# Two-pass graph-attention kernel: shorter prologue and epilogue (weight folding, value scaling, block-interleaved aggregation, earlier verdict) and a new lower limit for accepting the fp16-split pass

A Trainium2 kernel in raw Bass, reviewed for correctness before it was run.

## The reference

~~~python
import numpy as np
import jax
import jax.numpy as jnp
def _softmax(x, axis=-1):
    return jax.nn.softmax(x, axis=axis)
def _gelu(x):
    return jax.nn.gelu(x, approximate=True)
def _silu(x):
    return jax.nn.silu(x)
def _sigmoid(x):
    return jax.nn.sigmoid(x)
def _layernorm(x, axis=-1, eps=1e-05):
    m = jnp.mean(x, axis=axis, keepdims=True)
    v = jnp.var(x, axis=axis, keepdims=True)
    return (x - m) / jnp.sqrt(v + eps)
def _scatter_add(tgt, idx, src, axis=0):
    return tgt.at[idx].add(src)
def _segment_sum(src, seg, n):
    return jax.ops.segment_sum(src, seg, n)
kernel_name = 'mk_adj_resnorm_d1_adj_r2_11e577'
def setup_inputs(seed: int=0):
    np.random.seed(seed)
    _w = jnp.asarray
    def _rec_inputs():
        import jax
        import jax.numpy as jnp
        _gk = jax.random.key(seed)
        x = -1.394e-06 + 0.9999 * jax.random.normal(jax.random.fold_in(_gk, 1), (8, 1024, 256), jnp.float32)
        _w = (1.0 + jnp.arange(1024, dtype=jnp.float32)) ** (-0.5)
        _w = _w / _w.mean()
        _pij = jnp.clip(0.00390625 * _w[:, None] * _w[None, :], 0.0, 1.0)
        _a = jax.random.uniform(jax.random.fold_in(_gk, 2), (8, 1024, 1024)) < _pij
        adj = _a.astype(jnp.int32)
        return (x, adj)
    x, adj = _rec_inputs()
    def _L0_gnn_setup():
        import jax, jax.numpy as jnp
        import numpy as np
        NEG_INF = -1000000000.0
        NEG_SLOPE = 0.2
        def gat_layer(x, mask, W, a_src, a_dst, bias, concat):
            B, N, _ = x.shape
            H, F = a_src.shape
            xl = (x @ W).reshape(B, N, H, F)
            asrc = jnp.einsum('bnhf,hf->bnh', xl, a_src)
            adst = jnp.einsum('bnhf,hf->bnh', xl, a_dst)
            e = jax.nn.leaky_relu(asrc[:, :, None, :] + adst[:, None, :, :], NEG_SLOPE)
            e = jnp.where(mask[..., None], e, NEG_INF)
            attn = jax.nn.softmax(e, axis=1)
            out = jnp.einsum('bsdh,bshf->bdhf', attn, xl)
            if concat:
                out = out.reshape(B, N, H * F)
            else:
                out = out.mean(axis=2)
            return out + bias
        key = jax.random.key(seed)
        ks = jax.random.split(key, 10)
        B, N, Din, Fh, H, Dout = (8, 512, 256, 128, 4, 256)
        s = 0.05
        return {'adj': jax.random.randint(ks[0], (B, N, N), 0, 2, dtype=jnp.int32), 'x': jax.random.normal(ks[1], (B, N, Din), dtype=jnp.float32), 'W1': jax.random.normal(ks[2], (Din, H * Fh), dtype=jnp.float32) * s, 'att_src1': jax.random.normal(ks[3], (H, Fh), dtype=jnp.float32) * s, 'att_dst1': jax.random.normal(ks[4], (H, Fh), dtype=jnp.float32) * s, 'b1': jax.random.normal(ks[5], (H * Fh,), dtype=jnp.float32) * s, 'W2': jax.random.normal(ks[6], (H * Fh, Dout), dtype=jnp.float32) * s, 'att_src2': jax.random.normal(ks[7], (1, Dout), dtype=jnp.float32) * s, 'att_dst2': jax.random.normal(ks[8], (1, Dout), dtype=jnp.float32) * s, 'b2': jax.random.normal(ks[9], (Dout,), dtype=jnp.float32) * s}
    _L0_gnn_all = _L0_gnn_setup()
    _L0_gnn_in = {k: v for k, v in _L0_gnn_all.items() if k in ('W1', 'att_src1', 'att_dst1', 'b1', 'W2', 'att_src2', 'att_dst2', 'b2')}
    del _L0_gnn_all
    return {'x': x, 'adj': adj, 'L0_gnn_W1': _L0_gnn_in['W1'], 'L0_gnn_att_src1': _L0_gnn_in['att_src1'], 'L0_gnn_att_dst1': _L0_gnn_in['att_dst1'], 'L0_gnn_b1': _L0_gnn_in['b1'], 'L0_gnn_W2': _L0_gnn_in['W2'], 'L0_gnn_att_src2': _L0_gnn_in['att_src2'], 'L0_gnn_att_dst2': _L0_gnn_in['att_dst2'], 'L0_gnn_b2': _L0_gnn_in['b2']}
def reference(x, adj, L0_gnn_W1, L0_gnn_att_src1, L0_gnn_att_dst1, L0_gnn_b1, L0_gnn_W2, L0_gnn_att_src2, L0_gnn_att_dst2, L0_gnn_b2):
    import jax
    import jax.numpy as jnp
    def _L0_gnn_ref(adj, x, W1, att_src1, att_dst1, b1, W2, att_src2, att_dst2, b2):
        import jax, jax.numpy as jnp
        import numpy as np
        NEG_INF = -1000000000.0
        NEG_SLOPE = 0.2
        def gat_layer(x, mask, W, a_src, a_dst, bias, concat):
            B, N, _ = x.shape
            H, F = a_src.shape
            xl = (x @ W).reshape(B, N, H, F)
            asrc = jnp.einsum('bnhf,hf->bnh', xl, a_src)
            adst = jnp.einsum('bnhf,hf->bnh', xl, a_dst)
            e = jax.nn.leaky_relu(asrc[:, :, None, :] + adst[:, None, :, :], NEG_SLOPE)
            e = jnp.where(mask[..., None], e, NEG_INF)
            attn = jax.nn.softmax(e, axis=1)
            out = jnp.einsum('bsdh,bshf->bdhf', attn, xl)
            if concat:
                out = out.reshape(B, N, H * F)
            else:
                out = out.mean(axis=2)
            return out + bias
        B, N, _ = adj.shape
        mask = (adj > 0) | jnp.eye(N, dtype=bool)[None]
        h = jax.nn.elu(gat_layer(x, mask, W1, att_src1, att_dst1, b1, concat=True))
        h = gat_layer(h, mask, W2, att_src2, att_dst2, b2, concat=False)
        return h
    x = _layernorm(x + _L0_gnn_ref(adj, x, L0_gnn_W1, L0_gnn_att_src1, L0_gnn_att_dst1, L0_gnn_b1, L0_gnn_W2, L0_gnn_att_src2, L0_gnn_att_dst2, L0_gnn_b2), axis=-1)
    return x
_drawn_inputs = setup_inputs
def setup_inputs(seed=0):
    import zlib
    import numpy as np
    out = dict(_drawn_inputs(seed))
    spreads = {}
    factors = {'L0_gnn_att_dst1': 3.422, 'L0_gnn_att_dst2': 5.377}
    for name, (base, spread) in spreads.items():
        noise = np.random.default_rng([zlib.crc32(name.encode()), seed]).standard_normal(out[name].shape)
        drawn = base * np.exp(spread * noise) if base else spread * noise
        out[name] = jnp.asarray(drawn.astype(out[name].dtype))
    for name, factor in factors.items():
        out[name] = (out[name] * factor).astype(out[name].dtype)
    return out
~~~

## The kernel before

This version passed the check below.

Parts that the change does not touch are left out, as marked.

~~~python
from contextlib import ExitStack
import concourse.bass as bass
from concourse import mybir
ALU = mybir.AluOpType
ACT = mybir.ActivationFunctionType
AX = mybir.AxisListType
F32 = mybir.dt.float32
F16 = mybir.dt.float16
I32 = mybir.dt.int32
U8 = mybir.dt.uint8
RMAX = bass.bass_isa.ReduceOp.max
P = 128
SLOPE = 0.2
GAP = 1.0 - SLOPE
RANGE = 86.0
SPLIT_RANGE = 7.0
SPLIT_SPREAD = 6.0
SPLIT_LARGE = 6e4
SPLIT_SMALL = 1e9
G_FLOOR = -0.85
HI_FACTOR = 1.0 - 2.0 ** -11 - 2.0 ** -20
VSCALE = 256.0
EPS = 1e-5
XR = 4
UNITS = 5
def build_gat(nc, x, adj, W1, att_src1, att_dst1, b1, W2, att_src2, att_dst2, b2, out):
    B, N, D = x.shape
    H, F = att_src1.shape
    HF = H * F
    T = N // P
    KC = D // P
    FC = HF // P
    VW = F + 2
    V2W = D + 2
    S1 = H * T
    SLOTS = UNITS * T
    NA = 2 * H
    GB = 4
    GROUPS = S1 // GB
    assert F == P and T == 8 and KC == 2
    htr_slot = [min(m + 3, S1 + 1) for m in range(S1)]
    elu_slot = [htr_slot[m + 3] + 1 for m in range(0, S1, 4)]
    L_PROJ1 = (9, 11, 12, 14, 15, 17, 18, 20)
    L_CHAIN1 = 21
    L_GROW1 = 27
    L_CHAIN2 = 0
    L_GROW2 = 7
    L_HIGH2 = 6
    L_LOW2 = 16
    L_P2 = 3 * T
    g1_rows = nc.dram_tensor("g1_rows", (H, N), F32).ap()
    g2_rows = nc.dram_tensor("g2_rows", (1, N), F32).ap()
    with ExitStack() as ctx:
        def sb(name, shape, dt=F32):
            return ctx.enter_context(nc.sbuf_tensor(name, shape, dt))
        def ps(name, shape, dt=F32):
            return ctx.enter_context(nc.psum_tensor(name, shape, dt))
        acc = [ps(f"acc{k}", [P, 512]) for k in range(4)]
        proj_ps = ps("proj_ps", [P, 512])
        xtr_ps = ps("xtr_ps", [P, 512])
# ... lines 61 to 72 left out
        mask = sb("mask", [P, 2, T, N], U8)
        mask2 = sb("mask2", [P, T, N], U8)
        p = sb("p", [P, 2, T, N])
        x_t = sb("x_t", [P, XR, D])
        xT = sb("xT", [P, 2, KC, P])
        raw1 = sb("raw1", [P, T, HF])
        raw2 = sb("raw2", [P, T, V2W])
        v1 = sb("v1", [P, T, H, VW])
        v2 = sb("v2", [P, T, V2W])
        v1s = v1[:].rearrange("p t h v -> p (t h v)").bitcast(F16).rearrange("p (t h k v) -> p t h k v", t=T, h=H, k=2)
        v2s = v2[:].rearrange("p t v -> p (t v)").bitcast(F16).rearrange("p (t k v) -> p t k v", t=T, k=2)
        p_pair = p[:].rearrange("p b t n -> p (b t n)").bitcast(F16).rearrange("p (b t n k) -> p b t n k", b=2, t=T, k=2)
        ab = sb("ab", [P, T, NA])
        amax = sb("amax", [P, H])
        A1 = sb("A1", [P, H])
        aC = sb("aC", [P, T, H])
        bC = sb("bC", [P, T, H])
        ug1 = sb("ug1", [P, 2, 2, H * T])
        exp1 = sb("exp1", [P, 2, H * T])
# ... lines 92 to 121 left out
        def one_pass(split, pass_ctx, semaphores):
            def sem(name):
                semaphores.append(nc.alloc_semaphore(f"{name}_{'split' if split else 'general'}"))
                return semaphores[-1]
            params1_loaded = sem("params1_loaded")
            params2_loaded = sem("params2_loaded")
# ... lines 128 to 204 left out
            def hold(engine, semaphore, value):
                engine.wait_ge(semaphore, value)
                engine.sem_inc(held, 1)
            reach = SPLIT_RANGE if split else RANGE
            def has(i):
                if isinstance(i, int):
                    return 0 <= i < B, i >= 1, i < B - 1
                return True, True, True
            def first(i, n):
                return isinstance(i, int) and i < n
            def proj1_slot(i, n):
                return (n + 2, n) if first(i, 0) else (L_PROJ1[n], L_PROJ1[n] - 2)
            def mask_slot(i, s):
                return s + 1 if first(i, 0) else L_PROJ1[s]
            def run(engine, body):
                body(-1, 1)
                body(0, 0)
                with engine.Fori(1, B - 2, 2) as i:
                    body(i, 1)
                    body(i + 1, 0)
                body(B - 1, 1)
                body(B, 0)
            def when_needed(engine, program):
                if split:
                    program()
                else:
# ... lines 231 to 235 left out
            def _(sp):
# ... lines 237 to 244 left out
                def load_G1(b, q):
                    sp.dma_start(G1[:, q % 2, :], g1_rows[q].partition_broadcast(P)).then_inc(G1_loaded[q % 2], 16)
                def load_residual(b, d, i):
                    hold(sp, out_stored[d % XR], 16 * (2 * b + d // XR + 1))
                    sp.dma_start(y[:, d % XR, :], x[b, d * P:(d + 1) * P, :]).then_inc(res_loaded[d % XR], 16)
                def store_y(b, d):
                    hold(sp, y_ready, b * T + d + 1)
                    sp.dma_start(out[b, d * P:(d + 1) * P, :], y[:, d % XR, :]).then_inc(out_stored[d % XR], 16)
                def body(i, par):
                    l1, l2, nxt = has(i)
                    for L in range(SLOTS + 2):
# ... lines 256 to 259 left out
                        if l1 and L == S1:
                            hold(sp, p1_ready, S1 * (i + 1))
                            if l2:
                                hold(sp, p2_ready, i * T)
                            sp.dma_start(mask2[:], mask[:, par, :, :]).then_inc(mask_copied, 16)
                        if nxt and L == 0 and not first(i, 0):
                            for s in range(2):
# ... lines 267 to 272 left out
                        if l2 and L == L_GROW2 + 2:
                            hold(sp, grow2_ready, i)
                            sp.dma_start(g2_rows.rearrange("a (t c) -> (a t) c", c=P), grow2[:]).then_inc(g2_stored, 16)
                            hold(sp, g2_stored, 16 * i)
                            sp.dma_start(G2[:], g2_rows[0].partition_broadcast(P)).then_inc(G2_loaded, 16)
                        if nxt and L == L_GROW1 + 1:
                            if l1:
# ... lines 280 to 295 left out
                def start():
# ... lines 297 to 302 left out
                    if split:
                        for dst, src in (
                            (w1[:], W1.rearrange("(c p) n -> p c n", p=P)),
                            (p[:, 0, 0, 0:HF], att_src1.rearrange("h f -> (h f)").partition_broadcast(P)),
                            (p[:, 0, 0, HF:2 * HF], att_dst1.rearrange("h f -> (h f)").partition_broadcast(P)),
                        ):
                            sp.dma_start(dst, src).then_inc(params1_loaded, 16)
                    for s in range(2):
                        load_adj(0, s, -1)
                    if split:
                        for dst, src in (
                            (w2[:, :, 0:D], W2.rearrange("(c p) n -> p c n", p=P)),
                            (p[:, 1, 0, 0:D], att_src2.rearrange("h f -> (h f)").partition_broadcast(P)),
                            (p[:, 1, 0, D:2 * D], att_dst2.rearrange("h f -> (h f)").partition_broadcast(P)),
                            (bias2[:], b2.partition_broadcast(P)),
                        ):
                            sp.dma_start(dst, src).then_inc(params2_loaded, 16)
                        sp.dma_start(bias1[:], b1.rearrange("(h f) -> f h", f=F),
                                     allow_slow_non_contiguous=True).then_inc(params2_loaded, 16)
                def program():
                    start()
                    run(sp, body)
                    for k in range(XR):
# ... lines 326 to 328 left out
            def _(pe):
                def transpose_x(b, n, i):
                    pe.wait_ge(x_loaded[n % XR], 16 * (2 * b + n // XR + 1))
                    if not first(i, 0) or n >= 1:
                        pe.wait_ge(xT_ready, b * T + n)
                    for c in range(KC):
                        last = nc.tensor.transpose(xtr_ps[:, c * P:(c + 1) * P], x_t[:, n % XR, c * P:(c + 1) * P], ident[:])
                    last.then_inc(xtr_done, 1)
                def project1(b, n, i):
                    pe.wait_ge(xT_ready, b * T + n + 1)
                    dst = acc[n % 4] if first(i, 0) else proj_ps
                    if first(i, 0):
                        if n == 0 and split:
                            pe.wait_ge(w1_ready, 1)
                        if n >= 4:
                            pe.wait_ge(v1_raw, b * T + n - 3)
                    elif n == 0:
                        if not first(i, 1):
                            pe.wait_ge(v2_raw, i * T)
                        pe.wait_ge(grow1_ready, i + 1)
                        if has(i)[1]:
                            pe.wait_ge(grow2_ready, i)
                    else:
                        pe.wait_ge(v1_raw, b * T + n)
                    for c in range(KC):
                        nc.tensor.matmul(misc_ps[:, n * NA:(n + 1) * NA], xT[:, n % 2, c, :], w1ab[:, c, :],
                                         start=(c == 0), stop=(c == KC - 1))
                    for c in range(KC):
                        last = nc.tensor.matmul(dst[:, 0:HF], xT[:, n % 2, c, :], w1[:, c, :],
                                                start=(c == 0), stop=(c == KC - 1))
                    last.then_inc(proj1_done, 1)
                def transpose_h(i, m):
                    pe.wait_ge(z0_ready, i * S1 + m + 1)
                    if m % GB == 0 and (not first(i, 1) or m >= 1):
                        pe.wait_ge(z_ready, i * GROUPS + m // GB)
                    nc.tensor.transpose(htr_ps[:, (m % GB) * P:(m % GB + 1) * P], z0[:, m % 4, :], ident[:]).then_inc(htr_done, 1)
                def project2(i, n):
                    if split and n == 0 and first(i, 1):
                        pe.wait_ge(w2_ready, 1)
                    if n % GB == 0:
# ... lines 369 to 375 left out
                    for c in range(FC):
                        last = nc.tensor.matmul(proj_ps[:, 0:V2W], hT[:, c, n * P:(n + 1) * P], w2[:, c, :],
                                                start=(c == 0), stop=(c == FC - 1))
                    last.then_inc(proj2_done, 1)
                def products(dst, buf, s, d, v, v_hi, v_lo):
                    block = slice(d * P, (d + 1) * P)
                    if not split:
                        return nc.tensor.matmul(dst, p[:, buf, s, block], v, start=(s == 0), stop=(s == T - 1))
                    p_hi, p_lo = p_pair[:, buf, s, block, 1], p_pair[:, buf, s, block, 0]
                    nc.tensor.matmul(dst, p_hi, v_lo, start=(s == 0), stop=False)
                    nc.tensor.matmul(dst, p_hi, v_hi, start=False, stop=False)
                    return nc.tensor.matmul(dst, p_lo, v_hi, start=False, stop=(s == T - 1))
                def aggregate1(i, par, u, d):
                    m = u * T + d
                    if m >= 4:
                        pe.wait_ge(z0_ready, i * S1 + m - 3)
                    elif not first(i, 1):
                        pe.wait_ge(y_summed, i * T + m - 3)
                    for s in range(T):
                        if d == 0:
                            if u == 0:
                                pe.wait_ge(v1_ready, i * T + s + 1)
                            pe.wait_ge(p1_ready, i * S1 + m + s + 1)
                        last = products(acc[d % 4][:, 0:F + 1], (par + u) % 2, s, d, v1[:, s, u, 0:F + 1],
                                        v1s[:, s, u, 0, 0:F + 1], v1s[:, s, u, 1, 0:F + 1])
                    last.then_inc(agg1_done, 1)
                def aggregate2(i, par, d):
                    if d >= 4:
                        pe.wait_ge(y_summed, i * T + d - 3)
                    elif has(i)[0]:
                        pe.wait_ge(z0_ready, i * S1 + S1 + d - 3)
                    else:
                        pe.wait_ge(y_summed, i * T + d - 3)
                    for s in range(T):
                        if d == 0:
                            pe.wait_ge(v2_ready, (i - 1) * T + s + 1)
                            pe.wait_ge(p2_ready, (i - 1) * T + s + 1)
                        last = products(acc[d % 4][:, 0:D + 1], par, s, d, v2[:, s, 0:D + 1],
                                        v2s[:, s, 0, 0:D + 1], v2s[:, s, 1, 0:D + 1])
                    last.then_inc(agg2_done, 1)
                def body(i, par):
                    l1, l2, nxt = has(i)
                    for L in range(SLOTS):
                        if l1 and L < S1:
                            aggregate1(i, par, L // T, L % T)
                        if l2 and L >= S1:
                            aggregate2(i, par, L - S1)
                        if l2 and L == L_GROW2:
                            pe.wait_ge(ug2_ready, i)
                            if l1:
                                pe.wait_ge(grow1_ready, i + 1)
                            nc.tensor.transpose(misc_ps[0:T, P:2 * P], ug2[:, 1, :], ident[:]).then_inc(grow2_turned, 1)
                        for n in range(T):
                            if nxt and L == proj1_slot(i, n)[0]:
                                project1(i + 1, n, i)
                        for n in range(T):
                            if nxt and L == proj1_slot(i, n)[1]:
                                transpose_x(i + 1, n, i)
                        if nxt and L == L_GROW1:
# ... lines 435 to 448 left out
            def _(act):
                def copy_den1(i, m):
                    act.wait_ge(agg1_done, i * S1 + m + 1)
                    nc.scalar.copy(den[:, m % 4:m % 4 + 1], acc[m % 4][:, F:F + 1]).then_inc(den_copied, 1)
                def normalise1(i, m):
                    act.wait_ge(rden_ready, i * S1 + m + 1)
                    if not first(i, 1) or m >= 4:
                        act.wait_ge(htr_done, i * S1 + m - 3)
                    nc.scalar.activation(z0[:, m % 4, :], acc[m % 4][:, 0:F], ACT.Copy,
                                         scale=rden[:, m % 4:m % 4 + 1]).then_inc(z0_ready, 1)
                def elu_exp(i, g):
                    q = g * GB // T
# ... lines 461 to 470 left out
                def copy_xT(b, n, i):
                    act.wait_ge(xtr_done, b * T + n + 1)
                    if not first(i, 0) or n >= 2:
                        act.wait_ge(proj1_done, b * T + n - 1)
                    nc.scalar.copy(xT[:, n % 2, :, :].rearrange("p c n -> p (c n)"), xtr_ps[:, 0:KC * P]).then_inc(xT_ready, 1)
                def copy_raw1(b, n, i):
                    act.wait_ge(proj1_done, b * T + n + 1)
# ... lines 478 to 480 left out
                    if split:
                        if not first(i, 0) or n >= 1:
                            act.wait_ge(v1_raw, b * T + n)
                        nc.scalar.activation(squares[:], src[:, 0:HF], ACT.Square, accum_out=norms[:, 0, n:n + 1])
                    nc.scalar.mul(raw1[:, n, :], src[:, 0:HF], VSCALE).then_inc(v1_raw, 1)
                def finish_v1(b, n, l1):
                    if n == 0:
                        act.wait_ge(E1_ready, b + 1)
                        act.wait_ge(v1_raw, (b + 1) * T)
                        if l1:
                            act.wait_ge(agg1_done, b * S1)
                        nc.scalar.mul(v1s[:, :, :, 0, F] if split else v1[:, :, :, F], E1[:], VSCALE)
                    dst = v1s[:, n, :, 0, 0:F] if split else v1[:, n, :, 0:F]
                    for q in range(H):
                        last = nc.scalar.activation(dst[:, q, :], raw1[:, n, q * F:(q + 1) * F], ACT.Copy, scale=E1[:, n, q:q + 1])
                    last.then_inc(v1_hi, 1)
                def finish_v2(i, n):
                    if n == 0:
                        act.wait_ge(E2_ready, i)
                        act.wait_ge(v2_raw, i * T)
                        act.wait_ge(agg2_done, i * T)
                        nc.scalar.mul(v2s[:, :, 0, D] if split else v2[:, :, D], E2[:], VSCALE)
                    dst = v2s[:, n, 0, 0:D] if split else v2[:, n, 0:D]
                    nc.scalar.activation(dst, raw2[:, n, 0:D], ACT.Copy, scale=E2[:, n:n + 1]).then_inc(v2_hi, 1)
                def copy_raw2(i, n):
                    act.wait_ge(proj2_done, i * T + n + 1)
                    if n == 0 and not first(i, 1):
                        act.wait_ge(v2_ready, i * T)
                    if split:
                        nc.scalar.activation(squares[:, 0:D], proj_ps[:, 0:D], ACT.Square, accum_out=norms[:, 1, n:n + 1])
                    nc.scalar.mul(raw2[:, n, :], proj_ps[:, 0:V2W], VSCALE).then_inc(v2_raw, 1)
                def body(i, par):
                    l1, l2, nxt = has(i)
                    for L in range(SLOTS + 1):
# ... lines 515 to 531 left out
                        if l2 and L == L_GROW2 + 1:
                            act.wait_ge(grow2_turned, i)
                            nc.scalar.copy(grow2[:], misc_ps[0:T, P:2 * P]).then_inc(grow2_ready, 1)
                        if nxt and L == L_CHAIN1 + 4:
                            act.wait_ge(clamped1, 2 * (i + 2))
# ... lines 537 to 539 left out
                            nc.scalar.activation(exp1[:, 0, :].rearrange("p (t h) -> p t h", h=H),
                                                 aC[:], ACT.Exp, scale=-GAP).then_inc(exp1_ready, 1)
                        if nxt and L == L_GROW1 + 1:
                            act.wait_ge(grow1_turned, i + 2)
                            if not first(i, 0):
                                act.wait_ge(g1_stored, 16 * (i + 1))
                            nc.scalar.copy(grow1[:], misc_ps[0:H * T, P:2 * P]).then_inc(grow1_ready, 1)
                        if l1 and L in elu_slot:
                            elu_exp(i, elu_slot.index(L))
                        if l2 and 0 <= L - L_HIGH2 < T:
                            finish_v2(i, L - L_HIGH2)
                        if nxt and 0 <= L - S1 < T:
                            finish_v1(i + 1, L - S1, l1)
                def program():
                    run(act, body)
                when_needed(act, program)
            @block.gpsimd
            def _(pool):
                def invert1(i, m):
                    pool.wait_ge(den_copied, i * S1 + m + 1)
                    nc.gpsimd.tensor_tensor(rden[:, m % 4:m % 4 + 1], den[:, m % 4:m % 4 + 1], minus_one[:],
                                            ALU.pow).then_inc(rden_ready, 1)
                def inverse_deviation(b, d):
                    pool.wait_ge(var_ready, b * T + d + 1)
                    nc.gpsimd.tensor_tensor(rstd[:, d % 4, 1:2], rstd[:, d % 4, 0:1], halfpow[:], ALU.pow).then_inc(rstd_ready, 1)
                def bias_residual(b, d):
                    pool.wait_ge(res_loaded[d % XR], 16 * (2 * b + d // XR + 1))
                    nc.gpsimd.tensor_tensor(y[:, d % XR, :], y[:, d % XR, :], bias2[:], ALU.add).then_inc(res_biased, 1)
                def body(i, par):
                    l1, l2, nxt = has(i)
                    for L in range(SLOTS + 1):
                        if l1 and 1 <= L <= S1:
                            invert1(i, L - 1)
                        if l2 and L == L_CHAIN2 + 1:
                            hold(pool, amax2_ready, i)
                            nc.gpsimd.partition_all_reduce(A2[:], amax2[:], P, RMAX).then_inc(A2_ready, 1)
                        if nxt and L == L_CHAIN1 + 2:
                            hold(pool, amax_ready, i + 2)
                            nc.gpsimd.partition_all_reduce(A1[:], amax[:], P, RMAX).then_inc(A1_ready, 1)
                        if l2 and 1 <= L - S1 <= T:
                            inverse_deviation(i - 1, L - S1 - 1)
                        if l2 and 0 <= L - (S1 - 1) < T:
                            bias_residual(i - 1, L - (S1 - 1))
                def start():
                    nc.gpsimd.memset(halfpow[:], -0.5).then_inc(const_ready, 1)
                    nc.gpsimd.memset(minus_one[:], -1.0).then_inc(const_ready, 1)
                    nc.gpsimd.memset(ident[:], 0.0).then_inc(ident_cleared, 1)
                    pool.wait_ge(ident_cleared, 1)
                    nc.gpsimd.affine_select(out=ident[:], in_=ident[:], compare_op=ALU.not_equal, fill=1.0, base=0,
                                            pattern=[[-1, P]], channel_multiplier=1).then_inc(ident_ready, 1)
                    pool.wait_ge(const_ready, 2)
                    pool.wait_ge(params2_loaded, 16 * 5)
                def program():
                    if split:
                        start()
                    run(pool, body)
                    if split:
                        pool.wait_ge(bounds_ready, 1)
                        nc.gpsimd.partition_all_reduce(bounds_all[:].rearrange("p k l -> p (k l)"),
                                                       bounds[:].rearrange("p k l -> p (k l)"), P, RMAX).then_inc(bounds_reduced, 1)
                when_needed(pool, program)
            @block.vector
            def _(dve):
                def make_mask(b, par, s):
                    if s == 0 and not first(b, 2):
                        dve.wait_ge(mask_copied, 16 * (b - 1))
                    dve.wait_ge(adj_loaded[s % 2], 16 * (4 * b + s // 2 + 1))
                    nc.vector.tensor_scalar(mask[:, par, s, :], adj_t[s % 2][:], 0.0, None, ALU.is_gt).then_inc(mask_compared, 1)
                    dve.wait_ge(mask_compared, b * T + s + 1)
                    own = mask[:, par, s, s * P:(s + 1) * P]
                    nc.vector.tensor_tensor(own, own, ident8[:], ALU.max).then_inc(mask_ready, 1)
                def weights1(b, par, u, s):
                    if u == 0:
                        dve.wait_ge(mask_ready, b * T + s + 1)
                    if s == 0:
                        dve.wait_ge(G1_loaded[u % 2], 16 * (2 * b + u // 2 + 1))
                    nc.vector.scalar_tensor_tensor(out=p[:, (par + u) % 2, s, :], in0=G1[:, u % 2, :], scalar=ug1[:, par, 0, s * H + u:s * H + u + 1],
                                                   in1=mask[:, par, s, :], op0=ALU.max, op1=ALU.mult).then_inc(p1_ready, 1)
                def weights2(i, par, s):
                    if s == 0:
                        dve.wait_ge(G2_loaded, 16 * i)
# ... lines 621 to 630 left out
                def invert2(i, d):
                    q = (i - 1) * T + d + 1
                    dve.wait_ge(agg2_done, i * T + d + 1)
                    nc.vector.reciprocal(rden2[:, d % 4:d % 4 + 1], acc[d % 4][:, D:D + 1]).then_inc(rden2_ready, 1)
                def residual(i, d):
                    q = (i - 1) * T + d + 1
                    dve.wait_ge(rden2_ready, q)
                    dve.wait_ge(res_biased, q)
                    nc.vector.scalar_tensor_tensor(out=y[:, d % XR, :], in0=acc[d % 4][:, 0:D], scalar=rden2[:, d % 4:d % 4 + 1],
                                                   in1=y[:, d % XR, :], op0=ALU.mult, op1=ALU.add).then_inc(y_summed, 1)
                def moments(i, d):
                    q = (i - 1) * T + d + 1
                    dve.wait_ge(y_summed, q + T)
                    nc.vector.bn_stats(stats[:, d % 4, :], y[:, d % XR, :]).then_inc(stats_ready, 1)
                    hold(dve, stats_ready, q)
# ... lines 646 to 668 left out
                def factors1(i, par, L):
                    k = i + 2
                    a, b = ab[:, :, 0:H], ab[:, :, H:NA]
                    if L == 0:
                        dve.wait_ge(proj1_done, k * T)
                        nc.vector.tensor_copy(ab[:].rearrange("p t j -> p (t j)"), misc_ps[:, 0:T * NA]).then_inc(ab_copied, 1)
                        dve.wait_ge(ab_copied, k)
                        nc.vector.tensor_reduce(amax[:], a.rearrange("p t h -> p h t"), AX.X, ALU.max).then_inc(amax_ready, 1)
                    if L == 3:
                        dve.wait_ge(A1_ready, k)
                        A = A1[:].unsqueeze(1).broadcast_to([P, T, H])
# ... lines 680 to 688 left out
                    if L == 5:
                        dve.wait_ge(exp1_ready, 2 * k)
                        pack(ug1[:, 1 - par, :, :].rearrange("p k n -> p (k n)"), exp1[:].rearrange("p k n -> p (k n)"),
                             hi1_packed, ug1_ready, k)
                def factors2(i, par, L):
                    a, b = raw2[:, :, D], raw2[:, :, D + 1]
                    if L == 0:
# ... lines 696 to 705 left out
                    if L == 5:
                        dve.wait_ge(exp2_ready, 2 * i)
                        pack(ug2[:].rearrange("p k n -> p (k n)"), exp2[:].rearrange("p k n -> p (k n)"),
                             hi2_packed, ug2_ready, i)
                def low_part1(n, b):
                    dve.wait_ge(v1_hi, b * T + n + 1)
                    if n == 0:
                        nc.vector.scalar_tensor_tensor(out=v1s[:, :, :, 1, F], in0=E1[:], scalar=VSCALE,
                                                       in1=v1s[:, :, :, 0, F], op0=ALU.mult, op1=ALU.subtract)
                    for q in range(H):
                        last = nc.vector.scalar_tensor_tensor(out=v1s[:, n, q, 1, 0:F], in0=raw1[:, n, q * F:(q + 1) * F],
                                                              scalar=E1[:, n, q:q + 1], in1=v1s[:, n, q, 0, 0:F],
                                                              op0=ALU.mult, op1=ALU.subtract)
                    last.then_inc(v1_lo, 1)
                def low_part2(n, i):
                    dve.wait_ge(v2_hi, (i - 1) * T + n + 1)
                    if n == 0:
                        nc.vector.scalar_tensor_tensor(out=v2s[:, :, 1, D], in0=E2[:], scalar=VSCALE,
                                                       in1=v2s[:, :, 0, D], op0=ALU.mult, op1=ALU.subtract)
                    nc.vector.scalar_tensor_tensor(out=v2s[:, n, 1, 0:D], in0=raw2[:, n, 0:D], scalar=E2[:, n:n + 1],
                                                   in1=v2s[:, n, 0, 0:D], op0=ALU.mult, op1=ALU.subtract).then_inc(v2_lo, 1)
                def body(i, par):
                    l1, l2, nxt = has(i)
                    for L in range(SLOTS + 2):
                        u, s = L // T, L % T
                        for n in range(T):
                            if nxt and L == mask_slot(i, n):
                                make_mask(i + 1, 1 - par, n)
                        if split and first(i, 0) and L == mask_slot(i, T - 1) + 1:
                            fold2()
                        if l1 and u < H - 1:
                            if s == 0 and u == 0 and not first(i, 1):
                                dve.wait_ge(agg2_done, i * T)
                            if s == 0 and u > 0:
                                dve.wait_ge(agg1_done, i * S1 + u * T)
                            weights1(i, par, u + 1, s)
                        if l2 and u == H - 1:
                            if s == 0 and l1:
                                dve.wait_ge(agg1_done, i * S1 + u * T)
                            weights2(i, par, s)
                        if nxt and u == H:
                            if s == 0 and l1:
                                dve.wait_ge(agg1_done, (i + 1) * S1)
                            weights1(i + 1, 1 - par, 0, s)
                        if nxt:
                            factors1(i, par, L - L_CHAIN1)
                        if l2:
                            factors2(i, par, L - L_CHAIN2)
                        if l1 and L - 1 in elu_slot:
                            elu(i, elu_slot.index(L - 1))
                        if l2 and 1 <= L - S1 <= T:
                            invert2(i, L - S1 - 1)
                        if split and nxt and u == H:
                            low_part1(s, i + 1)
                        if l2 and 1 <= L - S1 <= T:
                            residual(i, L - S1 - 1)
                        if l2 and 2 <= L - S1 <= T + 1:
                            layer_norm(i, L - S1 - 2)
                        if l2 and 1 <= L - S1 <= T:
                            moments(i, L - S1 - 1)
                        if split and l2 and 0 <= L - L_LOW2 < T:
                            low_part2(L - L_LOW2, i)
                def fold(folds, products, product_ready):
                    for n, (w, a, dst, factor) in enumerate(folds):
                        k = w.shape[-1]
                        if n >= 1:
                            dve.wait_ge(product_ready, n)
                        nc.vector.tensor_tensor_reduce(products[:, 0:k], w, a, factor, 0.0, ALU.mult, ALU.add,
                                                       dst).then_inc(product_ready, 1)
                    dve.wait_ge(product_ready, len(folds))
                def fold2():
                    dve.wait_ge(params2_loaded, 16 * 5)
                    fold([(w2[:, c, 0:D], p[:, 1, 0, g * D:(g + 1) * D], w2[:, c, D + g:D + g + 1], 1.0 / VSCALE)
                          for c in range(FC) for g in range(2)], p[:, 1, 1, :], fold2_product)
                    nc.vector.memset(rden2[:], 0.0).then_inc(w2_ready, 1)
                    dve.wait_ge(w2_ready, 1)
                def start():
                    dve.wait_ge(ident_ready, 1)
                    nc.vector.tensor_copy(ident8[:], ident[:]).then_inc(ident8_ready, 1)
                    dve.wait_ge(ident8_ready, 1)
                    dve.wait_ge(params1_loaded, 16 * 3)
                    folds = [(w1[:, c, q * F:(q + 1) * F], p[:, 0, 0, (g * H + q) * F:(g * H + q + 1) * F],
                              w1ab[:, c, g * H + q:g * H + q + 1], 1.0) for c in range(KC) for g in range(2) for q in range(H)]
                    fold(folds, p[:, 0, 1, :], fold_product)
                    nc.vector.memset(rden[:], 0.0).then_inc(w1_ready, 1)
                    dve.wait_ge(w1_ready, 1)
                    nc.vector.memset(bounds[:, 0, :], 0.0).then_inc(bounds1_taken, 1)
                    nc.vector.memset(bounds[:, 1, :], SPLIT_LARGE).then_inc(bounds2_taken, 1)
                    nc.vector.memset(bounds[:, 2, :], 0.0).then_inc(bounds2_taken, 1)
                    dve.wait_ge(bounds2_taken, 2)
                def judge():
                    dve.wait_ge(bounds1_taken, 5 * B + 1)
                    dve.wait_ge(bounds2_taken, 5 * B + 2)
                    least = bounds[:, 1:3, :].rearrange("p k l -> p (k l)")
                    nc.vector.tensor_scalar(least, least, -1.0, None, ALU.mult).then_inc(bounds_ready, 1)
                    dve.wait_ge(bounds_reduced, 1)
                    for k, limit in enumerate((SPLIT_LARGE, -SPLIT_SMALL, SPLIT_SPREAD)):
                        nc.vector.tensor_scalar(within[:, 2 * k:2 * k + 2], bounds_all[:, k, :], limit, None,
                                                ALU.is_le).then_inc(compared, 1)
                    dve.wait_ge(compared, 3)
                    nc.vector.tensor_reduce(verdict[:], within[:], AX.X, ALU.min)
                def program():
                    if split:
                        start()
                    run(dve, body)
                    if split:
                        judge()
                when_needed(dve, program)
        for split in (True, False):
            semaphores = []
            with ExitStack() as pass_ctx:
                one_pass(split, pass_ctx, semaphores)
            nc.clear_and_free_semaphores(semaphores)
            nc.all_engine_barrier()
_INS = ["x", "adj", "L0_gnn_W1", "L0_gnn_att_src1", "L0_gnn_att_dst1", "L0_gnn_b1", "L0_gnn_W2", "L0_gnn_att_src2",
        "L0_gnn_att_dst2", "L0_gnn_b2"]
_OUTS = [((8, 1024, 256), "float32")]
def kernel(**inputs):
# ... lines 824 to 829 left out
    for name in _INS:
        a = _np.ascontiguousarray(inputs[name])
        arrays[f"in_{name}_dram"] = a
        args.append(nc.dram_tensor(f"in_{name}_dram", a.shape, _mybir.dt.from_np(a.dtype), kind="ExternalInput").ap())
    for i, (shape, dtype) in enumerate(_OUTS):
        dt = _mybir.dt.from_np(_np.dtype(dtype))
        args.append(nc.dram_tensor(f"out_{i}_dram", shape, dt, kind="ExternalOutput").ap())
# ... lines 837 to 841 left out
~~~

## The change

The change shortens the un-overlapped first and last trips of the pipeline. The first projection starts as soon as W1 has landed, the second-layer fold moves into the first aggregation trip with its scratch in `raw2`, and batch 0's values are scaled right after their factors exist. The first four destination blocks at each end are aggregated together, source tile by source tile, so TensorE follows the weights as they appear. The verdict on the split pass is computed inside the last trip, and `SPLIT_SMALL` becomes 16, so the general pass runs only when the data needs it.

~~~diff
--- before.py
+++ after.py
@@ -15,9 +15,9 @@
 RANGE = 86.0
 SPLIT_RANGE = 7.0
 SPLIT_SPREAD = 6.0
 SPLIT_LARGE = 6e4
-SPLIT_SMALL = 1e9
+SPLIT_SMALL = 16.0
 G_FLOOR = -0.85
 HI_FACTOR = 1.0 - 2.0 ** -11 - 2.0 ** -20
 VSCALE = 256.0
 EPS = 1e-5
@@ -42,10 +42,12 @@
     elu_slot = [htr_slot[m + 3] + 1 for m in range(0, S1, 4)]
     L_PROJ1 = (9, 11, 12, 14, 15, 17, 18, 20)
     L_CHAIN1 = 21
     L_GROW1 = 27
+    L_FOLD2 = T
     L_CHAIN2 = 0
     L_GROW2 = 7
+    L_JUDGE = 8
     L_HIGH2 = 6
     L_LOW2 = 16
     L_P2 = 3 * T
     g1_rows = nc.dram_tensor("g1_rows", (H, N), F32).ap()
@@ -78,8 +80,9 @@
         raw1 = sb("raw1", [P, T, HF])
         raw2 = sb("raw2", [P, T, V2W])
         v1 = sb("v1", [P, T, H, VW])
         v2 = sb("v2", [P, T, V2W])
+        att2 = raw2[:].rearrange("p t v -> p (t v)")
         v1s = v1[:].rearrange("p t h v -> p (t h v)").bitcast(F16).rearrange("p (t h k v) -> p t h k v", t=T, h=H, k=2)
         v2s = v2[:].rearrange("p t v -> p (t v)").bitcast(F16).rearrange("p (t k v) -> p t k v", t=T, k=2)
         p_pair = p[:].rearrange("p b t n -> p (b t n)").bitcast(F16).rearrange("p (b t n k) -> p b t n k", b=2, t=T, k=2)
         ab = sb("ab", [P, T, NA])
@@ -215,8 +218,16 @@
             def proj1_slot(i, n):
                 return (n + 2, n) if first(i, 0) else (L_PROJ1[n], L_PROJ1[n] - 2)
             def mask_slot(i, s):
                 return s + 1 if first(i, 0) else L_PROJ1[s]
+            def v1_slot(i, n):
+                return L_CHAIN1 + 6 if first(i, 0) else S1 + n
+            def blocks1(i, u, d):
+                together = first(i, 1) and u == 0 and d < 4
+                return (range(4) if d == 0 else ()) if together else (d,)
+            def blocks2(i, d):
+                together = not has(i)[0] and d < 4
+                return (range(4) if d == 0 else ()) if together else (d,)
             def run(engine, body):
                 body(-1, 1)
                 body(0, 0)
                 with engine.Fori(1, B - 2, 2) as i:
@@ -311,10 +322,10 @@
                         load_adj(0, s, -1)
                     if split:
                         for dst, src in (
                             (w2[:, :, 0:D], W2.rearrange("(c p) n -> p c n", p=P)),
-                            (p[:, 1, 0, 0:D], att_src2.rearrange("h f -> (h f)").partition_broadcast(P)),
-                            (p[:, 1, 0, D:2 * D], att_dst2.rearrange("h f -> (h f)").partition_broadcast(P)),
+                            (att2[:, 0:D], att_src2.rearrange("h f -> (h f)").partition_broadcast(P)),
+                            (att2[:, D:2 * D], att_dst2.rearrange("h f -> (h f)").partition_broadcast(P)),
                             (bias2[:], b2.partition_broadcast(P)),
                         ):
                             sp.dma_start(dst, src).then_inc(params2_loaded, 16)
                         sp.dma_start(bias1[:], b1.rearrange("(h f) -> f h", f=F),
@@ -338,9 +349,9 @@
                     pe.wait_ge(xT_ready, b * T + n + 1)
                     dst = acc[n % 4] if first(i, 0) else proj_ps
                     if first(i, 0):
                         if n == 0 and split:
-                            pe.wait_ge(w1_ready, 1)
+                            pe.wait_ge(params1_loaded, 16 * 3)
                         if n >= 4:
                             pe.wait_ge(v1_raw, b * T + n - 3)
                     elif n == 0:
                         if not first(i, 1):
@@ -350,13 +361,15 @@
                             pe.wait_ge(grow2_ready, i)
                     else:
                         pe.wait_ge(v1_raw, b * T + n)
                     for c in range(KC):
-                        nc.tensor.matmul(misc_ps[:, n * NA:(n + 1) * NA], xT[:, n % 2, c, :], w1ab[:, c, :],
-                                         start=(c == 0), stop=(c == KC - 1))
-                    for c in range(KC):
                         last = nc.tensor.matmul(dst[:, 0:HF], xT[:, n % 2, c, :], w1[:, c, :],
                                                 start=(c == 0), stop=(c == KC - 1))
+                    if first(i, 0) and n == 0 and split:
+                        pe.wait_ge(w1_ready, 1)
+                    for c in range(KC):
+                        last = nc.tensor.matmul(misc_ps[:, n * NA:(n + 1) * NA], xT[:, n % 2, c, :], w1ab[:, c, :],
+                                         start=(c == 0), stop=(c == KC - 1))
                     last.then_inc(proj1_done, 1)
                 def transpose_h(i, m):
                     pe.wait_ge(z0_ready, i * S1 + m + 1)
                     if m % GB == 0 and (not first(i, 1) or m >= 1):
@@ -384,43 +397,49 @@
                     p_hi, p_lo = p_pair[:, buf, s, block, 1], p_pair[:, buf, s, block, 0]
                     nc.tensor.matmul(dst, p_hi, v_lo, start=(s == 0), stop=False)
                     nc.tensor.matmul(dst, p_hi, v_hi, start=False, stop=False)
                     return nc.tensor.matmul(dst, p_lo, v_hi, start=False, stop=(s == T - 1))
-                def aggregate1(i, par, u, d):
-                    m = u * T + d
-                    if m >= 4:
-                        pe.wait_ge(z0_ready, i * S1 + m - 3)
-                    elif not first(i, 1):
-                        pe.wait_ge(y_summed, i * T + m - 3)
+                def aggregate1(i, par, u, blocks):
+                    for d in blocks:
+                        m = u * T + d
+                        if m >= 4:
+                            pe.wait_ge(z0_ready, i * S1 + m - 3)
+                        elif not first(i, 1):
+                            pe.wait_ge(y_summed, i * T + m - 3)
                     for s in range(T):
-                        if d == 0:
+                        if 0 in blocks:
                             if u == 0:
                                 pe.wait_ge(v1_ready, i * T + s + 1)
-                            pe.wait_ge(p1_ready, i * S1 + m + s + 1)
-                        last = products(acc[d % 4][:, 0:F + 1], (par + u) % 2, s, d, v1[:, s, u, 0:F + 1],
-                                        v1s[:, s, u, 0, 0:F + 1], v1s[:, s, u, 1, 0:F + 1])
-                    last.then_inc(agg1_done, 1)
-                def aggregate2(i, par, d):
-                    if d >= 4:
-                        pe.wait_ge(y_summed, i * T + d - 3)
-                    elif has(i)[0]:
-                        pe.wait_ge(z0_ready, i * S1 + S1 + d - 3)
-                    else:
-                        pe.wait_ge(y_summed, i * T + d - 3)
+                            pe.wait_ge(p1_ready, i * S1 + u * T + s + 1)
+                        for d in blocks:
+                            last = products(acc[d % 4][:, 0:F + 1], (par + u) % 2, s, d, v1[:, s, u, 0:F + 1],
+                                            v1s[:, s, u, 0, 0:F + 1], v1s[:, s, u, 1, 0:F + 1])
+                            if s == T - 1:
+                                last.then_inc(agg1_done, 1)
+                def aggregate2(i, par, blocks):
+                    for d in blocks:
+                        if d >= 4:
+                            pe.wait_ge(y_summed, i * T + d - 3)
+                        elif has(i)[0]:
+                            pe.wait_ge(z0_ready, i * S1 + S1 + d - 3)
+                        else:
+                            pe.wait_ge(y_summed, i * T + d - 3)
                     for s in range(T):
-                        if d == 0:
+                        if 0 in blocks:
                             pe.wait_ge(v2_ready, (i - 1) * T + s + 1)
                             pe.wait_ge(p2_ready, (i - 1) * T + s + 1)
-                        last = products(acc[d % 4][:, 0:D + 1], par, s, d, v2[:, s, 0:D + 1],
-                                        v2s[:, s, 0, 0:D + 1], v2s[:, s, 1, 0:D + 1])
-                    last.then_inc(agg2_done, 1)
+                        for d in blocks:
+                            last = products(acc[d % 4][:, 0:D + 1], par, s, d, v2[:, s, 0:D + 1],
+                                            v2s[:, s, 0, 0:D + 1], v2s[:, s, 1, 0:D + 1])
+                            if s == T - 1:
+                                last.then_inc(agg2_done, 1)
                 def body(i, par):
                     l1, l2, nxt = has(i)
                     for L in range(SLOTS):
                         if l1 and L < S1:
-                            aggregate1(i, par, L // T, L % T)
+                            aggregate1(i, par, L // T, blocks1(i, L // T, L % T))
                         if l2 and L >= S1:
-                            aggregate2(i, par, L - S1)
+                            aggregate2(i, par, blocks2(i, L - S1))
                         if l2 and L == L_GROW2:
                             pe.wait_ge(ug2_ready, i)
                             if l1:
                                 pe.wait_ge(grow1_ready, i + 1)
@@ -547,10 +566,11 @@
                         if l1 and L in elu_slot:
                             elu_exp(i, elu_slot.index(L))
                         if l2 and 0 <= L - L_HIGH2 < T:
                             finish_v2(i, L - L_HIGH2)
-                        if nxt and 0 <= L - S1 < T:
-                            finish_v1(i + 1, L - S1, l1)
+                        for n in range(T):
+                            if nxt and L == v1_slot(i, n):
+                                finish_v1(i + 1, n, l1)
                 def program():
                     run(act, body)
                 when_needed(act, program)
             @block.gpsimd
@@ -572,8 +592,12 @@
                             invert1(i, L - 1)
                         if l2 and L == L_CHAIN2 + 1:
                             hold(pool, amax2_ready, i)
                             nc.gpsimd.partition_all_reduce(A2[:], amax2[:], P, RMAX).then_inc(A2_ready, 1)
+                        if split and not l1 and l2 and L == L_JUDGE:
+                            pool.wait_ge(bounds_ready, 1)
+                            nc.gpsimd.partition_all_reduce(bounds_all[:].rearrange("p k l -> p (k l)"),
+                                                           bounds[:].rearrange("p k l -> p (k l)"), P, RMAX).then_inc(bounds_reduced, 1)
                         if nxt and L == L_CHAIN1 + 2:
                             hold(pool, amax_ready, i + 2)
                             nc.gpsimd.partition_all_reduce(A1[:], amax[:], P, RMAX).then_inc(A1_ready, 1)
                         if l2 and 1 <= L - S1 <= T:
@@ -592,12 +616,8 @@
                 def program():
                     if split:
                         start()
                     run(pool, body)
-                    if split:
-                        pool.wait_ge(bounds_ready, 1)
-                        nc.gpsimd.partition_all_reduce(bounds_all[:].rearrange("p k l -> p (k l)"),
-                                                       bounds[:].rearrange("p k l -> p (k l)"), P, RMAX).then_inc(bounds_reduced, 1)
                 when_needed(pool, program)
             @block.vector
             def _(dve):
                 def make_mask(b, par, s):
@@ -730,9 +750,9 @@
                         u, s = L // T, L % T
                         for n in range(T):
                             if nxt and L == mask_slot(i, n):
                                 make_mask(i + 1, 1 - par, n)
-                        if split and first(i, 0) and L == mask_slot(i, T - 1) + 1:
+                        if split and first(i, 1) and l1 and L == L_FOLD2:
                             fold2()
                         if l1 and u < H - 1:
                             if s == 0 and u == 0 and not first(i, 1):
                                 dve.wait_ge(agg2_done, i * T)
@@ -750,14 +770,19 @@
                         if nxt:
                             factors1(i, par, L - L_CHAIN1)
                         if l2:
                             factors2(i, par, L - L_CHAIN2)
+                        if split and not l1 and l2 and L == L_JUDGE:
+                            judge()
+                        if split and not l1 and l2 and L == S1 + 1:
+                            decide()
                         if l1 and L - 1 in elu_slot:
                             elu(i, elu_slot.index(L - 1))
                         if l2 and 1 <= L - S1 <= T:
                             invert2(i, L - S1 - 1)
-                        if split and nxt and u == H:
-                            low_part1(s, i + 1)
+                        for n in range(T):
+                            if split and nxt and L == v1_slot(i, n):
+                                low_part1(n, i + 1)
                         if l2 and 1 <= L - S1 <= T:
                             residual(i, L - S1 - 1)
                         if l2 and 2 <= L - S1 <= T + 1:
                             layer_norm(i, L - S1 - 2)
@@ -774,10 +799,10 @@
                                                        dst).then_inc(product_ready, 1)
                     dve.wait_ge(product_ready, len(folds))
                 def fold2():
                     dve.wait_ge(params2_loaded, 16 * 5)
-                    fold([(w2[:, c, 0:D], p[:, 1, 0, g * D:(g + 1) * D], w2[:, c, D + g:D + g + 1], 1.0 / VSCALE)
-                          for c in range(FC) for g in range(2)], p[:, 1, 1, :], fold2_product)
+                    fold([(w2[:, c, 0:D], att2[:, g * D:(g + 1) * D], w2[:, c, D + g:D + g + 1], 1.0 / VSCALE)
+                          for c in range(FC) for g in range(2)], att2[:, 2 * D:3 * D], fold2_product)
                     nc.vector.memset(rden2[:], 0.0).then_inc(w2_ready, 1)
                     dve.wait_ge(w2_ready, 1)
                 def start():
                     dve.wait_ge(ident_ready, 1)
@@ -797,8 +822,9 @@
                     dve.wait_ge(bounds1_taken, 5 * B + 1)
                     dve.wait_ge(bounds2_taken, 5 * B + 2)
                     least = bounds[:, 1:3, :].rearrange("p k l -> p (k l)")
                     nc.vector.tensor_scalar(least, least, -1.0, None, ALU.mult).then_inc(bounds_ready, 1)
+                def decide():
                     dve.wait_ge(bounds_reduced, 1)
                     for k, limit in enumerate((SPLIT_LARGE, -SPLIT_SMALL, SPLIT_SPREAD)):
                         nc.vector.tensor_scalar(within[:, 2 * k:2 * k + 2], bounds_all[:, k, :], limit, None,
                                                 ALU.is_le).then_inc(compared, 1)
@@ -807,10 +833,8 @@
                 def program():
                     if split:
                         start()
                     run(dve, body)
-                    if split:
-                        judge()
                 when_needed(dve, program)
         for split in (True, False):
             semaphores = []
             with ExitStack() as pass_ctx:
~~~

## The check

The check is the build for the chip, then a run in the instruction-level simulator with its race detector on. The run must end, and the outputs must be finite and agree with the reference within bounds. The ways it can end:

A. it passes
B. a data race: two accesses to the same memory (SBUF, PSUM or DRAM) that nothing orders, a PSUM bank conflict among them
C. a semaphore race: a wait that different increments can meet, or an increment or clear that is not ordered with a wait and can change what the wait sees
D. deadlock or hang: instructions wait on each other for ever, whether the build finds the cycle, the simulator stops, or the run times out
E. NaN or inf turns up in an output or on the way
F. wrong values: finite, but they differ from the reference by more than the check allows
G. a read of memory that was never written or still holds another tile's data, or an access out of bounds
H. the build refuses the kernel: no space, an operand or instruction that the hardware rules do not allow, or a check of the builder such as low-precision accumulation
I. the chip stops the program with an error

## The review, before the run

**`att2` over `raw2` (least trusted).**
- The two attention rows occupy columns 0–511 and the fold products 512–767 of 2064, so they do not overlap.
- The DMAs are complete at `params2_loaded` ≥ 80, which is five DMAs of 16. `fold2` waits for the full count, which the Trainium skill (DMA: Bandwidth & Descriptors) says is the only value that proves the data landed.
- `raw2` is next written by `copy_raw2(0, 0)`. It waits `proj2_done`, and PE waits `w2_ready` before `project2(0, 0)`. `w2_ready` follows `dve.wait_ge(product_ready, len(folds))`, so every read and scratch write is ordered before the overwrite.
- The move is needed: body(0) writes `p[:, 1]` from slot 0, and `fold2` now runs at slot 8.

**Ordering lost when `fold2` left body(-1).**
- `bias1` also arrives under `params2_loaded`, and `elu_exp(0, 0)` runs at slot 7, before `fold2`.
- Pool's `start()` still has `pool.wait_ge(params2_loaded, 16 * 5)`. Every `rden_ready` comes after it, and ACT waits `rden_ready` before the `z0` that feeds the transpose. The order survives.
- DVE's `elu` at slot 8 comes after `fold2` in program order.

**`project1`.**
- The main matmuls need only `w1`, covered by `params1_loaded` ≥ 48 (three DMAs).
- `w1ab` is covered by the `w1_ready` wait before its first read.
- `last` is reassigned in the second loop, so `proj1_done` still follows both products. That protects `xT` reuse and DVE's read of `misc_ps`.
- The existing `grow1_ready` and `grow2_ready` waits still precede all `misc_ps` writes.

**Blocks aggregated together.**
- With `range(4)` the four open groups are in `acc[0..3]`, one bank each. The Trainium skill (PSUM — Partial Sum Buffer) limits a start's clearing to its own bank, so no group destroys another.
- For i=0, `v1_ready` ≥ 1 implies `v1_raw` ≥ 8 through `finish_v1`, so ACT has finished reading all four banks.
- For i=B the four waits are `y_summed` ≥ 61..64. The existing waits imply a starting offset of 8, so these are met by residuals of trip B-1. No wait depends on the current trip.
- Slots d=1..3 receive `()` and emit nothing. Each block increments once, at s=7, in order, so the counts stay 32 and 8 per trip.
- A loop register fails `isinstance(i, int)` and `has(i)[0]` is true, so the loop keeps `(d,)`.

**Early `v1`.**
- In body(-1) ACT runs `finish_v1` at slot 27, after the slot-25 exponentials and all raw copies.
- DVE runs `low_part1` at slot 27, after the slot-26 `pack`. PE's slot-27 transpose and ACT's slot-28 copy wait on nothing later, so there is no cycle.
- Later trips keep slots 32–39.

**Verdict.**
- `factors2(B)` has its stages at 0, 3 and 5, ahead of `judge()` at 8. The bounds updates are in elided lines. The visible DVE body has no other likely place for them; a later one would hang `bounds2_taken` ≥ 42.
- Pool reduces at slot 8 after `bounds_ready`; DVE consumes at slot 33 after `bounds_reduced`.
- The condition `not l1 and l2` selects only i=B.
- `verdict` is still written before the barrier that ends the pass.

**Numerics.**
- The old limit 1e9 could never be met, because the minimum starts at 6e4. The general pass therefore always overwrote the split result. Now the split result may be the output.
- Three fp16 products keep roughly 21 bits, and the clamp is checked by `SPLIT_SPREAD`. Estimated layer-1 squared norms are near 300, and attention spreads stay under 6.
- If hub nodes in layer 2 fall below the limit, the general pass runs as before. Both outcomes look accurate.

No new allocation is made, and all `raw2` columns are written before layer 2 reads them.

Chances: A 82%, B 5%, C 2%, D 4%, E 1%, F 4%, G 1%, H 1%, I 0%.

Forecast: A

## The result

The version passed the check.

## Which parts matter

Each of these was run through the same check:

- the change without its part at lines 354 to 422 (from `nc.tensor.matmul(misc_ps[:, n * NA:(n + 1) * NA], xT[:, n % 2, c, :], `) of the kernel before: read memory that it had not written, or went out of bounds ("RuntimeError: Attempt to read data for sbuf tensor w1ab (id: 9) accessed memory that's partially uninitialized")
- the change without its part at lines 551 to 599 (from `if nxt and 0 <= L - S1 < T:`) of the kernel before: deadlocked ("DeadlockException: Deadlock detected! / simulate(): machine quiescent with 57 timeline(s) still parked — deadlock: /   core 0 I-10004: parked on SemWait { wait: SyncWait { sync_type: semaphore, id: 97, ant_name: Some("barrier_Pool_Activation_PE_DVE_SP_release"), wait_mode: sem_ge_imm, wait_value: Some(1), wait_reg: None }, receive_overhead_ns: 4 }")

## Why

As far as the printed lines show, the changed places hold because each moved read still waits for its writer and no moved wait closes a cycle. Two runs with a part left out bear on these two points.

**`w1ab` in `project1`.** The first wait is now `pe.wait_ge(params1_loaded, 16 * 3)`, which covers the DMAs of `w1` and of the two attention rows. `w1ab` is produced later, by DVE's `fold`, and DVE raises `w1_ready` after it. The new order puts the `w1` matmuls first, then `pe.wait_ge(w1_ready, 1)`, then the `misc_ps` matmuls that read `w1ab`. Leaving out the part at lines 354 to 422 restores the old order, without the second wait, and the old aggregation functions, while the weakened first wait stays. Nothing then holds the `w1ab` matmuls until the fold has finished, and the run stopped with "Attempt to read data for sbuf tensor w1ab (id: 9) accessed memory that's partially uninitialized". `proj1_done` still rides on the last matmul of the second loop.

**The verdict.** In code order, Pool in trip B runs its bounds reduce at slot 8 (`L_JUDGE`). It reaches `inverse_deviation(7, 0)` at slot 33, where it waits for `var_ready` ≥ 57. DVE runs `judge()` at slot 8. At slot 33 it runs `decide()`, which waits for `bounds_reduced`, and only after that the residuals and moments of that trip. So the reduce has to stand before that `inverse_deviation` in Pool's program.

The part at lines 551 to 599 holds that move. Without it, Pool's reduce stands after the whole of `run(pool, body)`. DVE at slot 33 waits for Pool's reduce, Pool at its own slot 33 waits for DVE's later `var_ready`, and neither goes on. The run deadlocked. The message names only a parked barrier wait, and the emitter of `var_ready` is in left-out lines, so this pair comes from reading the code. The same part also holds ACT's `v1_slot` change. The visible lines show no cycle from that half alone: in body(-1), DVE at slot 27 would wait for ACT's slots 32–39, and no visible ACT wait there depends on DVE's slot 27 or later. That half was not run alone.

**`fold2` and `att2`.** `fold2` now runs at slot 8 of body(0). In that trip `weights1` with u + 1 = 1 writes `p[:, 1, s]` at slots 0–7, so attention rows left in `p[:, 1, 0]` would have been overwritten first (not run). In `raw2` they are safe: `fold2` waits `params2_loaded` ≥ 80. The first overwrite, `copy_raw2(0, 0)`, waits `proj2_done`, which follows PE's `pe.wait_ge(w2_ready, 1)`.

**Four blocks together.** The open groups lie in `acc[0]` to `acc[3]`, each [128, 512] fp32, a whole bank. Each block increments once, at `s == T - 1`, in the order of d, and the calls for d = 1 to 3 receive `()`. The totals remain 32 and 8 per trip. In trip B the four `y_summed` waits ask for 61 to 64. With the starting offset of 8 that the other waits imply, the residuals of trip B-1 supply these. Had one of the four needed a residual of trip B, PE would have stopped before any product of that trip (not run).

**What is not settled.** The old limit `1e9` could not be met by a minimum that starts at `SPLIT_LARGE` = 6e4. With 16.0 it can. No output shows which pass wrote the result that passed, how near the bounds it came, or how near the verdict is to its limits. The left-out bounds updates must meet `judge()`'s counts of 41 and 42 by slot 8, since the run ended.

## On a chip

The pass does not show that a chip would choose the same pass or stay within the same margin: the Trainium skill (ScalarE: Activation LUTs) gives a measured error of up to 165 ULP for `exp` on trn2 over inputs in [1,2), and `exp` feeds the attention weights. Nothing shown says whether the simulator models that error, nor whether the earlier starts save time on hardware.

## The review in hindsight

The forecast was right. The step that decided it for `project1` was the pairing of each operand with its own semaphore: `w1` with `params1_loaded`, and "`w1ab` is covered by the `w1_ready` wait before its first read". The left-out run failed at exactly that operand.

The least complete step is the verdict paragraph, though what it states is right: "Pool reduces at slot 8 after `bounds_ready`; DVE consumes at slot 33 after `bounds_reduced`." It gives the two slots but does not say what Pool does between its reduce and the end. Pool's `inverse_deviation` at slot 33 waits for `var_ready`, and DVE runs that trip's moments after `decide()`. That coupling makes the early reduce a necessity, and by the code it is a place where a slip deadlocks. The review put the least trust in `att2`; no run left that part out, so it is neither confirmed nor refuted as the riskiest.

## What to carry to other kernels

When a start wait is weakened so that work begins earlier, list every operand behind it and find the new wait for each one; an operand that another engine computes needs a wait that covers that write before its first read, as `w1ab` did. When a cross-engine handshake moves into a loop body, compare the places of both ends in code order with every other wait that ties the two engines in that trip, directly or through a third engine. A reduce left behind at the end of one engine's program can close a cycle although each wait looks reachable alone.
